# A change to a kernel

A Trainium2 kernel in raw Bass. Each change is traced through the code before it is run; then its result is given, and at the end why.

## The inputs

From the reference program:

~~~python
kernel_name = 'mk_decoder_postln_d1_seqx_r4_7d43ac'
~~~

The reference program's inputs, by name, type and shape:

~~~text
x: float32 [32, 256, 256]
ctx_1024: float32 [32, 256, 256]
mask_BxSxS2_bf0: bool [32, 256, 256]
L0_attn_lmlg: float32 [256]
L0_attn_theta: float32 [256]
L0_attn_last_conv_init: float32 [256]
L0_xattn_Wq: float32 [256, 256]
L0_xattn_bq: float32 [256]
L0_xattn_Wk: float32 [256, 256]
L0_xattn_bk: float32 [256]
L0_xattn_Wv: float32 [256, 256]
L0_xattn_bv: float32 [256]
L0_xattn_ln_g: float32 [256]
L0_xattn_ln_b: float32 [256]
L0_ffn_scale: float32 [256]
L0_ffn_centroids: float32 [8, 256]
L0_ffn_up_w: float32 [8, 256, 1024]
L0_ffn_down_w: float32 [8, 512, 256]
~~~

## The kernel

This version passes the check below. Parts that the changes do not touch are left out, as marked.

~~~python
import numpy as np
import concourse.bass as bass
from concourse import mybir
from contextlib import ExitStack
F32 = mybir.dt.float32
F32R = mybir.dt.float32r
BF16 = mybir.dt.bfloat16
U32 = mybir.dt.uint32
I32 = mybir.dt.int32
ALU = mybir.AluOpType
ACT = mybir.ActivationFunctionType
AX = mybir.AxisListType
P = 128
SEQ, TOK, C = 32, 256, 256
NCH = C // P
NTC = TOK // P
H = 16
DH = C // H
HPC = H // NCH
E, HID = 8, 512
HCH = HID // P
UPW, DNW = NCH * 2 * HID, HCH * C
LN_EPS, RMS_EPS = 1e-5, 1e-6
ROWW = C + 2
CAP = SEQ * TOK + P
PAD = E * CAP
NTILES = SEQ * TOK // P + E - 1
# ... lines 28 to 34 left out
HI_AT = {(SEQ - 3, 14): (0,), (SEQ - 2, 4): (1,), (SEQ - 2, 8): (4,), (SEQ - 1, 1): (2,), (SEQ - 1, 6): (3,)}
LO_AT = {(SEQ - 2, 3): (0,), (SEQ - 2, 10): (1,), (SEQ - 1, 3): (4,), (SEQ - 1, 8): (2,), (SEQ - 1, 13): (3,)}
# ... lines 37 to 41 left out
STACK = 3 * DH
AUG = STACK + 1
# ... lines 44 to 47 left out
class Item:
# ... lines 49 to 61 left out
    def edge(self):
        return not 5 <= self.k < SEQ - 3
    def within(self, lo, hi):
        return self.runtime or lo <= self.k < hi
def build(nc, x, ctx_in, lmlg, theta, last_conv, Wq, bq, Wk, bk, Wv, bv, ln_g, ln_b, ffn_scale, centroids, up_w, down_w, out):
    stack = ExitStack()
    with stack:
        def sb(name, shape, dt=F32):
            return stack.enter_context(nc.sbuf_tensor(name, shape, dt))
        def bank(name, scope=stack):
            return scope.enter_context(nc.psum_tensor(name, [P, 512], F32))
        def sem(name):
            return stack.enter_context(nc.semaphore(name))
        q_dram = nc.dram_tensor("q_pieces", (2, NCH, 2, P, TOK), F32)
        k_dram = nc.dram_tensor("k_pieces", (2, NCH, 2, P, TOK), F32)
        m_dram = nc.dram_tensor("neg_max", (2, 2, HPC, TOK), F32)
        buckets = nc.dram_tensor("buckets", (PAD + P, ROWW), F32)
        up_sb = sb("up_sb", [P, E * UPW], F32R)
        ident = sb("ident", [P, P])
        scale_bc = sb("scale_bc", [P, C])
        neg_half = sb("neg_half", [P, 1])
        filled = sb("filled", [P, E])
        pad_row = sb("pad_row", [P, ROWW])
        tile_row = sb("tile_row", [1, NTILES], I32)
        tile_up = sb("tile_up", [1, NTILES], I32)
        tile_dn = sb("tile_dn", [1, NTILES], I32)
        tail_row = sb("tail_row", [1, E], I32)
        base = sb("base", [1, E])
        tno = sb("tno", [1, NTILES])
        scan = sb("scan", [1, 2, 2 * E])
        first = sb("first", [1, 3, E + 1])
        first_end, first_no, first_rows = first[:, 0], first[:, 1], first[:, 2]
        phase1 = ExitStack()
        def sb1(name, shape, dt=F32):
            return phase1.enter_context(nc.sbuf_tensor(name, shape, dt))
        state = sb1("state", [P, 2, NTC, C])
        by_re = sb1("by_re", [P, 2, NTC, C])
        xt = sb1("xt", [P, 2, NTC, C])
        ct = sb1("ct", [P, 2, NTC, C])
        x1T = sb1("x1T", [P, NCH, TOK])
        ctT = sb1("ctT", [P, NCH, TOK])
        q32 = sb1("q32", [P, NCH, TOK])
        k32 = sb1("k32", [P, NCH, TOK])
        q_hi = sb1("q_hi", [P, NCH, TOK], F32R)
        q_lo = sb1("q_lo", [P, NCH, TOK], F32R)
        k_hi = sb1("k_hi", [P, NCH, TOK], F32R)
        k_lo = sb1("k_lo", [P, NCH, TOK], F32R)
        wq_sb = sb1("wq_sb", [P, NCH, C])
        wk_sb = sb1("wk_sb", [P, NCH, C])
# ... lines 111 to 120 stand in the diff
        o = sb1("o", [P, NTC, C])
        oq = sb1("oq", [P, NTC, C])
        y1, y2 = o, oq
        xnT = sb1("xnT", [P, NCH, TOK])
        xw = sb1("xw", [P, NTC, C])
# ... lines 126 to 138 left out
        ones_bf = sb1("ones_bf", [P, P], BF16)
        before = sb1("before", [P, P], BF16)
# ... lines 141 to 144 left out
        neg_max = sb1("neg_max_sb", [P, 2, NTC, H])
        nm_row = sb1("nm_row", [HPC, TOK], F32R)
# ... lines 147 to 151 left out
        rden = sb1("rden", [P, NTC, H])
# ... lines 153 to 158 left out
        row = sb1("row", [P, 2, NTC, ROWW])
# ... lines 160 to 169 left out
        ids = sb1("ids", [P, SEQ, NTC], I32)
        S_ps = [bank("S0", phase1), bank("S1", phase1)]
        T_ps = [bank("T0", phase1), bank("T1", phase1)]
        O_ps = bank("O", phase1)
        M_ps = [bank(n, phase1) for n in ("M0", "M1", "M2")]
        phase1.close()
# ... lines 176 to 183 stand in the diff
        names = """angles_in past_in params fill setup_pool setup_dve setup_act setup_pe pads ups ident_ok
            x_in0 x_in1 ctx_in0 ctx_in1 conv u_ok ln1 rstd1 x1_ok x1T_pe x1T_ok ctT_pe ctT_ok
            q_pe q_ok k_pe k_ok q_cut k_cut v_pe v_ok q_out0 q_out1 k_out0 k_out1 stack0 stack1 s_pe max_ok
            negT neg_ok neg_out neg_in0 neg_in1 t_pe exp_ok pv o_ev x_pe o_ok qn_pe qn_ok oq_ok lnx rstdx
            x1b_ok y_ok ln2 rstd2 x2_ok rms xw_ok offset nx_ok xnT_pe xnT_ok dist_pe pick rank_pe slot_ok
            id_ok scat0 scat1 pool_waits sp_waits dve_waits"""
        s = {n: sem(n) for n in names.split()}
        x_in, ctx_in_s, q_out, k_out, stack_in = ([s[a + "0"], s[a + "1"]] for a in ("x_in", "ctx_in", "q_out", "k_out", "stack"))
        neg_in, scat = [s["neg_in0"], s["neg_in1"]], [s["scat0"], s["scat1"]]
        def wait(eng, name, item, per=1, j=None):
            if not item.runtime and item.k >= SEQ:
                item, j = Item(0, SEQ - 1), per
# ... lines 196 to 204 left out
        def wait_ring(eng, sm, item, ring, per):
            if not item.runtime:
                while item.k >= SEQ:
# ... lines 208 to 212 left out
        def steps(eng, body, end=SEQ):
            for n in range(-2, end):
                body(Item(0, n))
        def active(item):
            return item.within(0, SEQ)
        x_v = x.rearrange("n (c p) d -> p (n c) d", p=P)
        c_v = ctx_in.rearrange("n (c p) d -> p (n c) d", p=P)
        def bcast(v):
            return v.rearrange("(a n) -> a n", a=1).to_broadcast([P, C])
        def experts():
            RING = 4
# ... lines 224 to 238 stand in the diff
            skip = sb2("skip", [1, E])
            owned = sb2("owned", [1, NTILES])
            row_f = sb2("row_f", [1, 2, NTILES])
            eno_f = sb2("eno_f", [1, NTILES])
            past_e = sb2("past_early", [1, EARLY, E])
            picked_e = sb2("picked_early", [1, EARLY, E])
            st3 = sb2("st3", [P, 6])
            mv3 = sb2("mv3", [P, 2])
            rs3 = sb2("rs3", [P, 2])
            token = sb2("token", [P, 2], U32)
            XT_ps, A_ps, G_ps, GT_ps, Y_ps = (bank(n) for n in ("XT", "A", "G", "GT", "Y"))
            tile_in = [z[f"tile{r}"] for r in range(RING)]
# ... lines 251 to 278 left out
            def is_step(t, k):
                return not t.runtime and t.k == k
            def active(item):
                return item.within(0, NTILES)
# ... lines 283 to 289 stand in the diff
                    wait(sp, "y_pe", d - 2)
                    r = sp.value_load(tile_dn[0:1, bass.ds(d.times(1), 1)], min_val=0, max_val=(E - 1) * HCH)
                    sp.dma_start(dn_sb[:, d.mod(2)].rearrange("p (o n) -> p o n", o=HCH), dn_v[:, bass.ds(r, HCH), :]).then_inc(dn_in[d.mod(2)], 16)
                def step(t):
# ... lines 294 to 296 left out
                    if is_step(n, EARLY):
                        sp.wait_ge(s["pads"], 16)
                        for p in range(2):
                            sp.wait_ge(scat[p], 16 * NTC * SEQ // 2)
                        sp.wait_ge(z["tails"], 16 * E)
                        sp.wait_ge(z["table"], TABLE)
                    if active(n):
                        if n.runtime or n.k >= RING:
                            wait(sp, "token_ok", n - RING)
# ... lines 306 to 317 stand in the diff
                    sp.wait_ge(scat[p], 16 * NTC * ((SEQ - 2 - p) // 2))
                steps(sp, step)
                for p in range(2):
                    sp.wait_ge(sent[p], 16 * ((NTILES + 1 - p) // 2))
            def gpsimd(pool, between):
                g = nc.gpsimd
                def step(t):
                    m, f = t - 1, t - 2
                    if active(f):
                        wait(pool, "res_ok", f)
                        wait(pool, "token_ok", f)
                        g.indirect_dma_start(out=out_rows, out_offset=bass.IndirectOffsetOnAxis(ap=token[:, f.mod(2):f.mod(2) + 1], axis=0),
                                             in_=res[:, f.mod(2), :], in_offset=None, bounds_check=SEQ * TOK - 1,
                                             oob_is_err=False).then_inc(sent[f.mod(2)], 16)
                    if active(m):
                        wait(pool, "ln3", m, 2)
                        g.tensor_scalar(rs3[:, 0:1], mv3[:, 1:2], LN_EPS, None, ALU.add).then_inc(z["rstd3"], 1)
                        wait(pool, "rstd3", m, 2, 1)
                        g.tensor_tensor(rs3[:, 1:2], rs3[:, 0:1], neg_half[:, :], ALU.pow).then_inc(z["rstd3"], 1)
                    between(t)
# ... lines 338 to 344 stand in the diff
                        wait(act, "gT_pe", m)
                        wait(act, "y_pe", m - 2)
                        a_.activation(gT[:, m.mod(2)], GT_ps[:, :], ACT.Copy).then_inc(z["gT_ok"], 1)
                    if active(t):
                        wait(act, "g_pe", t)
                        wait(act, "gated_ok", m)
                        a_.activation(gate[:, :], G_ps[:, :], ACT.Silu).then_inc(z["gate_ok"], 1)
                    if active(n):
# ... lines 353 to 358 stand in the diff
                t_ = nc.tensor
                def up(ps, xT, off):
                    terms = [(w, src, c) for c in range(NCH) for w, src in ((0, up_hi), (0, up_sb), (1, up_hi))]
                    for k, (w, src, c) in enumerate(terms):
                        last = t_.matmul(ps[:, :], xT[:, w, c * P:(c + 1) * P], src[:, bass.ds(off + c * 2 * HID, HID)],
                                         start=(k == 0), stop=(k == len(terms) - 1))
                    return last
                def step(t):
                    m, n = t - 1, t + 1
                    if active(m):
                        wait(pe, "gated_ok", m)
                        wait(pe, "gT_ok", m - 1)
                        for c in range(HCH):
                            last = t_.transpose(GT_ps[:, c * P:(c + 1) * P], gated[:, c * P:(c + 1) * P], ident[:, :])
                        last.then_inc(z["gT_pe"], 1)
                    if is_step(t, 0):
# ... lines 375 to 377 left out
                    if is_step(t, EARLY):
                        pe.wait_ge(z["table"], TABLE)
                    if active(t):
                        off = pe.value_load(tile_up[0:1, bass.ds(t.times(1), 1)], min_val=0, max_val=(E - 1) * UPW)
                        wait(pe, "xsT_lo", t)
                        wait(pe, "gate_ok", m)
                        up(G_ps, xsT[:, t.mod(2)], off + HID).then_inc(z["g_pe"], 1)
                    if active(n):
                        wait(pe, "xs_ok", n)
                        wait(pe, "xsT_lo", t)
                        for c in range(NCH):
                            last = t_.transpose(XT_ps[:, c * P:(c + 1) * P], xs[:, c * P:(c + 1) * P], ident[:, :])
                        last.then_inc(z["xsT_pe"], 1)
# ... lines 391 to 393 left out
                    if active(m):
# ... lines 395 to 397 left out
                        for c in range(HCH):
                            last = t_.matmul(Y_ps[:, 0:C], gT[:, m.mod(2), c * P:(c + 1) * P], dn_sb[:, m.mod(2), c * C:(c + 1) * C],
                                             start=(c == 0), stop=(c == HCH - 1))
                        last.then_inc(z["y_pe"], 1)
                    between(t)
                steps(pe, step)
            def early_table(dve):
# ... lines 405 to 412 left out
                wait_full = Item(0, SEQ - 4)
                dve.wait_ge(s["slot_ok"], wait_full.times(SLOT, 4))
                setup(v.tensor_tensor(count[:, :], filled[0:1, :], base[:, :], ALU.subtract))
# ... lines 416 to 424 left out
                setup(v.tensor_tensor(past_e[:, :, :], tno[:, 0:EARLY].unsqueeze(2).to_broadcast(every),
                                      first_end[:, 1:E + 1].unsqueeze(1).to_broadcast(every), ALU.is_ge))
                setup(v.tensor_reduce(eno_f[:, 0:EARLY], past_e[:, :, :], AX.X, ALU.add))
                setup(v.tensor_tensor(picked_e[:, :, :], past_e[:, :, :], skip[:, :].unsqueeze(1).to_broadcast(every), ALU.mult))
# ... lines 429 to 431 left out
                setup(v.tensor_scalar(tile_up[:, 0:EARLY], eno_f[:, 0:EARLY], float(E - 1), float(UPW), ALU.min, ALU.mult))
                setup(v.tensor_scalar(tile_dn[:, 0:EARLY], eno_f[:, 0:EARLY], float(E - 1), float(HCH), ALU.min, ALU.mult))
                assert done[0] == EARLY_TABLE
            def vector(dve, between):
# ... lines 436 to 441 left out
                every = [1, MAIN, E]
                row_m, eno_m = row_f[:, :, 0:MAIN], eno_f[:, 0:MAIN]
                def table(part):
                    if part == 0:
                        setup(v.tensor_tensor(count[:, :], filled[0:1, :], base[:, :], ALU.subtract))
# ... lines 447 to 455 left out
                    if part == 1:
                        setup(v.tensor_tensor(past[:, :, :], tno[:, 0:MAIN].unsqueeze(2).to_broadcast(every),
                                              ends.unsqueeze(1).to_broadcast(every), ALU.is_ge))
                        setup(v.tensor_reduce(eno_m, past[:, :, :], AX.X, ALU.add))
                        setup(v.tensor_scalar(tile_up[:, EARLY:NTILES], eno_m, float(E - 1), float(UPW), ALU.min, ALU.mult))
                        setup(v.tensor_scalar(tile_dn[:, EARLY:NTILES], eno_m, float(E - 1), float(HCH), ALU.min, ALU.mult))
                    if part == 2:
                        setup(v.tensor_tensor(picked[:, :, :], past[:, :, :], skip[:, :].unsqueeze(1).to_broadcast(every), ALU.mult))
                        setup(v.tensor_reduce(row_m[:, 0], picked[:, :, :], AX.X, ALU.add))
                        setup(v.scalar_tensor_tensor(row_m[:, 1], tno[:, 0:MAIN], float(P), row_m[:, 0], ALU.mult, ALU.add))
                        setup(v.tensor_scalar(row_m[:, 1], row_m[:, 1], first_rows[:, 0:1], -float(PAD), ALU.add, ALU.add))
                        setup(v.tensor_tensor(owned[:, 0:MAIN], tno[:, 0:MAIN], ends[:, E - 1:E].to_broadcast([1, MAIN]), ALU.is_lt))
                        setup(v.tensor_tensor(row_m[:, 0], row_m[:, 1], owned[:, 0:MAIN], ALU.mult))
                        setup(v.tensor_scalar(tile_row[:, EARLY:NTILES], row_m[:, 0], float(PAD), None, ALU.add))
                        assert done[0] == TABLE
                def step(t):
# ... lines 472 to 480 left out
                    if active(t):
# ... lines 482 to 484 left out
                        v.tensor_tensor(gated[:, :], A_ps[:, :], gate[:, :], ALU.mult).then_inc(z["gated_ok"], 1)
                    nn = t + 2
                    if active(nn):
                        wait_ring(dve, tile_in[nn.mod(RING)], nn, RING, 16)
                        wait(dve, "xsT_pe", n)
                        v.scalar_tensor_tensor(xs[:, :], xr[:, nn.mod(RING), 0:C], xr[:, nn.mod(RING), C:C + 1], scale_bc[:, :],
                                               ALU.mult, ALU.mult).then_inc(z["xs_ok"], 1)
                    if active(m):
                        wait(dve, "y_pe", m)
                        wait(dve, "res_ok", f)
                        v.scalar_tensor_tensor(y[:, :], xr[:, m.mod(RING), 0:C], 2.0, Y_ps[:, 0:C],
# ... lines 496 to 499 left out
                        v.tensor_copy(token[:, m.mod(2):m.mod(2) + 1], xr[:, m.mod(RING), C + 1:C + 2].bitcast(U32)).then_inc(z["token_ok"], 1)
# ... lines 501 to 505 left out
            return sync, gpsimd, scalar, tensor, vector, early_table, is_step
        sync2, gpsimd2, scalar2, tensor2, vector2, early_table, is_step = experts()
        last3 = [Item(0, SEQ - 3), Item(0, SEQ - 2), Item(0, SEQ - 1)]
        with nc.Block() as block:
            @block.sync
            def _(sp):
# ... lines 512 to 523 left out
                def write_neg(item, half):
# ... lines 525 to 527 left out
                    wait(sp, "neg_ok", item, 2, half + 1)
                    wait(sp, neg_in[half], item - 2, 16)
                    sp.dma_start(m_dram[p, half], nm_row[:, :].bitcast(F32)).then_inc(s["neg_out"], 16)
                def read_neg(item, half):
                    if not active(item):
# ... lines 533 to 539 stand in the diff
                        sp.dma_start(dram[item.mod(2), :, w].rearrange("o p t -> p o t"), piece[:, :, :].bitcast(F32))\
                            .then_inc(out[item.mod(2)], 16)
                def read_stack(item, half, st, dram, out, once, twice):
                    if not active(item):
                        return
                    p = item.mod(2)
# ... lines 546 to 560 stand in the diff
                for c in range(NTC):
                    sp.dma_start(state[:, 0, c, :], bcast(last_conv)).then_inc(s["past_in"], 16)
                load_x(Item(0, 0))
                load_context(Item(0, 0))
                load_context(Item(0, 1))
# ... lines 566 to 580 left out
                def ups(e):
                    dst = up_sb[:, e * UPW:(e + 1) * UPW].bitcast(F32).rearrange("p (o n) -> p o n", o=NCH)
                    sp.dma_start(dst, up_w[e].rearrange("(o p) n -> p o n", p=P)).then_inc(s["ups"], 16)
                def step(t):
# ... lines 585 to 591 left out
                    if active(nxt):
                        for half in range(2):
                            wait(sp, stack_in[half], nxt - 2, 64)
# ... lines 595 to 609 left out
                steps(sp, step, SEQ + 1)
                sync2(sp)
            @block.gpsimd
            def _(pool):
                g = nc.gpsimd
                g.memset(ones_bf[:, :], 1.0).then_inc(s["setup_pool"], 1)
                g.memset(ident[:, :], 0.0).then_inc(s["ident_ok"], 1)
                pool.wait_ge(s["ident_ok"], 1)
                g.affine_select(out=ident[:, :], in_=ident[:, :], compare_op=ALU.not_equal, fill=1.0, base=0,
                                pattern=[[-1, P]], channel_multiplier=1).then_inc(s["ident_ok"], 1)
                g.memset(state[:, 1], 0.0).then_inc(s["setup_pool"], 1)
                g.memset(neg_half[:, :], -0.5).then_inc(s["setup_pool"], 1)
# ... lines 622 to 624 left out
                g.iota(ids[:, :, :], pattern=[[TOK, SEQ], [P, NTC]], base=0, channel_multiplier=1).then_inc(s["setup_pool"], 1)
                g.iota(expert_no[:, :, :], pattern=[[0, NTC], [1, E]], base=0, channel_multiplier=0,
                       allow_small_or_imprecise_dtypes=True).then_inc(s["setup_pool"], 1)
                g.iota(filled[:, :], pattern=[[CAP, E]], base=0, channel_multiplier=0,
                       allow_small_or_imprecise_dtypes=True).then_inc(s["setup_pool"], 1)
                g.memset(bv_cut[:, :], 0.0).then_inc(s["setup_pool"], 1)
                kw = dict(allow_small_or_imprecise_dtypes=True, channel_multiplier=0, base=0)
                g.iota(base[:, :], pattern=[[CAP, E]], **kw).then_inc(z["table_pool"], 1)
# ... lines 633 to 636 left out
                g.affine_select(out=before[:, :], in_=before[:, :], compare_op=ALU.is_gt, fill=0.0, base=0,
# ... lines 638 to 644 left out
                re_b = decay_re.unsqueeze(1).to_broadcast([P, NTC, C])
                pair_b = decay[:, :, :].unsqueeze(2).to_broadcast(both)
                def conv_products(item):
# ... lines 648 to 652 left out
                    g.tensor_tensor(by_re[:, :, :, :], state[:, 0].unsqueeze(1).to_broadcast(both), pair_b, ALU.mult).then_inc(s["conv"], 1)
# ... lines 654 to 674 left out
                def rstd(item, ready, per, mv, rs, done):
# ... lines 676 to 680 left out
                    g.tensor_tensor(rs[:, 1], rs[:, 0], neg_half[:, :].to_broadcast([P, NTC]), ALU.pow).then_inc(s[done], 1)
                def rms(item):
# ... lines 683 to 693 left out
                    g.tensor_tensor(row[:, p, :, C], ms2[:, 2], neg_half[:, :].to_broadcast([P, NTC]), ALU.pow).then_inc(s["rms"], 1)
                def weigh(item):
# ... lines 696 to 699 left out
                    g.tensor_tensor(xw[:, :, :], row[:, item.mod(2), :, 0:C], scale_bc[:, :].unsqueeze(1).to_broadcast([P, NTC, C]),
                                    ALU.mult).then_inc(s["xw_ok"], 1)
                def scatter(item):
                    if not active(item):
                        return
                    p = item.mod(2)
                    wait(pool, "slot_ok", item, SLOT)
                    wait(pool, "id_ok", item)
                    wait(pool, "rms", item, 4)
                    for c in range(NTC):
                        g.indirect_dma_start(out=buckets[:, :], out_offset=bass.IndirectOffsetOnAxis(ap=slot[:, p, c:c + 1], axis=0),
                                             in_=row[:, p, c, :], in_offset=None, bounds_check=PAD - 1,
                                             oob_is_err=False).then_inc(scat[p], 16)
                def offset(item):
# ... lines 714 to 717 left out
                    g.tensor_tensor(dist[:, 0], cent_norm[:, :].unsqueeze(1).to_broadcast([P, NTC, E]),
                                    nx[:, :].unsqueeze(2).to_broadcast([P, NTC, E]), ALU.add).then_inc(s["offset"], 1)
# ... lines 720 to 725 left out
                def add_bias(a):
# ... lines 727 to 730 left out
                    g.tensor_tensor(x1[:, a.mod(4)], x1[:, a.mod(4)], b_bc[:, :].unsqueeze(1).to_broadcast([P, NTC, C]),
# ... lines 732 to 736 left out
                def step(t):
# ... lines 738 to 755 left out
                    scatter(b)
# ... lines 757 to 759 left out
                def between(t):
                    i, j, k = last3
                    if is_step(t, -2):
                        weigh(i)
# ... lines 764 to 772 stand in the diff
                    if is_step(t, 0):
                        root_2(k)
                        rms(k)
                        offset(j)
                    if is_step(t, 1):
                        weigh(k)
                    if is_step(t, 2):
                        scatter(j)
                        offset(k)
                    if is_step(t, 4):
                        scatter(k)
# ... lines 784 to 786 left out
            def _(act):
                a_ = nc.scalar
                act.wait_ge(s["setup_pool"], 1)
                a_.activation(v_aug[:, :, :, :].rearrange("p r k w -> p (r k w)"),
                              ones_bf[:, 0:1].to_broadcast([P, 4 * NTC * (H * VW + 32 - VW)]), ACT.Copy).then_inc(s["fill"], 1)
                act.wait_ge(s["angles_in"], 2 * 16)
                a_.activation(lm_t, lm_t, ACT.Exp).then_inc(s["setup_act"], 1)
                act.wait_ge(s["setup_act"], 1)
                a_.activation(decay_re, lm_t, ACT.Exp, scale=-1.0).then_inc(s["setup_act"], 1)
# ... lines 796 to 803 stand in the diff
                    a_.activation(nm_row[:, :], M_ps[b][0:HPC, 0:TOK], ACT.Copy).then_inc(s["neg_ok"], 1)
                def upper(e):
                    if e == 0:
                        act.wait_ge(s["ups"], 16 * E)
                        act.wait_ge(s["u_ok"], SEQ)
                        act.wait_ge(s["conv"], 5 * SEQ)
                    if e == 1:
                        act.wait_ge(s["ctT_pe"], SEQ)
                    if e == 2:
                        act.wait_ge(s["q_pe"], 2 * SEQ)
                        act.wait_ge(s["v_pe"], 2 * SEQ)
                        act.wait_ge(s["qn_pe"], SEQ)
                        act.wait_ge(s["q_cut"], SEQ)
                        act.wait_ge(s["k_cut"], SEQ)
                    if e == 3:
                        for p in range(2):
                            act.wait_ge(q_out[p], 32 * SEQ // 2)
                            act.wait_ge(k_out[p], 32 * SEQ // 2)
# ... lines 822 to 830 stand in the diff
                    wait(act, "pv", item, 4, 2 * pair + 2)
                    if pair == 0:
                        wait(act, "x_pe", item - 1, 2)
                    a_.activation(oT[:, 2 * pair:2 * pair + 2, :].rearrange("p g t -> p (g t)"), O_ps[:, :], ACT.Copy).then_inc(s["o_ev"], 1)
                def copy_context(item):
# ... lines 836 to 839 left out
                    a_.activation(ctT[:, :, :].rearrange("p o t -> p (o t)"), M_ps[0][:, :], ACT.Copy).then_inc(s["ctT_ok"], 1)
                def copy_values(item):
# ... lines 842 to 844 left out
                    wait(act, "pv", item - 4, 4)
                    a_.activation(v_aug[:, item.mod(4), :, 0:H * VW].rearrange("p k (h w) -> p k h w", w=VW)[:, :, :, 0:DH],
                                  M_ps[1][:, :].rearrange("p (k h w) -> p k h w", k=NTC, w=DH), ACT.Relu).then_inc(s["v_ok"], 1)
                def exponentials(prv, h):
                    if not active(prv):
                        return
                    wait(act, "t_pe", prv, H, h + 1)
                    if h % 4 == 0:
                        used = prv.times(4, h // 4 - 1) if h >= 8 else (prv - 1).times(4, h // 4 + 3)
                        wait_value(act, "pv", used)
                    a_.activation(probs[:, h % 8].rearrange("p k t -> p (k t)"), T_ps[h % 2][:, :], ACT.Exp,
                                  scale=DH ** -0.5).then_inc(s["exp_ok"], 1)
                def copy_rows(b, at):
# ... lines 858 to 861 left out
                    a_.activation(xnT[:, :, :].rearrange("p o t -> p (o t)"), M_ps[at][:, :], ACT.Copy).then_inc(s["xnT_ok"], 1)
                def squares(b):
# ... lines 864 to 868 left out
                    for c in range(NTC):
                        if c:
                            wait(act, "nx_ok", b, 2, 1)
                        a_.activation(junk[:, :], xw[:, c], ACT.Square, scale=row[:, b.mod(2), c, C:C + 1],
                                      accum_out=nx[:, c:c + 1]).then_inc(s["nx_ok"], 1)
                def drain():
                    i, j, k = last3
                    for h in range(4):
# ... lines 877 to 883 stand in the diff
                    for h in range(10, 12):
                        exponentials(k, h)
# ... lines 886 to 895 stand in the diff
                        copy_rows(j, 2)
                        squares(j)
                    if is_step(t, 2):
                        squares(k)
                        copy_rows(k, 0)
                def step(t):
                    prv, n, kv, a, b = t - 1, t + 1, t + 2, t - 2, t - 3
                    for h in range(H):
                        if h % 2 == 0:
                            exponentials(prv, h)
                            exponentials(prv, h + 1)
                        if h == 0 and t.k == -2:
                            copy_context(kv)
                        if h == 0:
                            if active(n):
                                wait(act, "x1T_pe", n)
                                wait(act, "q_pe", n - 1, 2)
                                a_.activation(x1T[:, :, :].rearrange("p o t -> p (o t)"), M_ps[0][:, :], ACT.Copy).then_inc(s["x1T_ok"], 1)
                        if h == 14 and active(n):
                            wait(act, "qn_pe", n)
                            wait(act, "oq_ok", n - 4, 2)
                            a_.activation(qn[:, n.mod(4)].rearrange("p c d -> p (c d)"), M_ps[2][:, :], ACT.Copy).then_inc(s["qn_ok"], 1)
# ... lines 918 to 928 left out
                        if h == 3:
                            if active(n):
# ... lines 931 to 933 left out
                                for dst in (q_hi, q32):
                                    for c in range(NCH):
                                        a_.activation(dst[:, c], M_ps[0][:, c * TOK:(c + 1) * TOK], ACT.Relu,
                                                      bias=bq_sb[:, c:c + 1]).then_inc(s["q_ok"], 1)
                        if h == 7 and active(kv):
# ... lines 939 to 941 left out
                            for dst in (k_hi, k32):
                                for c in range(NCH):
                                    a_.activation(dst[:, c], M_ps[1][:, c * TOK:(c + 1) * TOK], ACT.Relu,
# ... lines 945 to 953 left out
                        for e in HI_AT.get((t.k, h), ()):
                            upper(e)
# ... lines 956 to 959 left out
            def _(pe):
                t_ = nc.tensor
                pe.wait_ge(s["ident_ok"], 2)
                def centroid_flip():
                    wait(pe, "qn_ok", Item(0, 0))
                    for c in range(NCH):
                        last = t_.transpose(M_ps[2][:, c * E:(c + 1) * E], cent[:, c * P:(c + 1) * P], ident[0:E, 0:E])
                    last.then_inc(s["setup_pe"], 1)
                def centroid_norms():
                    pe.wait_ge(s["setup_dve"], CENT_SQ)
                    for c in range(NCH):
                        last = t_.matmul(M_ps[2][:, 64:64 + E], ones_r[:, :].bitcast(F32), cent_sq[:, c, :], start=(c == 0), stop=(c == NCH - 1))
                    last.then_inc(s["setup_pe"], 1)
                def flip(dst, src):
                    for oc in range(NCH):
                        for tc in range(NTC):
                            last = t_.transpose(dst[:, oc * TOK + tc * P:oc * TOK + (tc + 1) * P], src[:, tc, oc * P:(oc + 1) * P], ident[:, :])
                    return last
                def neg_flip(item, half, b):
                    wait(pe, "max_ok", item, H, HPC * (half + 1))
                    for c in range(NTC):
                        last = t_.transpose(M_ps[b][0:HPC, c * P:(c + 1) * P], neg_max[:, item.mod(2), c, half * HPC:(half + 1) * HPC], ident[:, :])
                    last.then_inc(s["negT"], 1)
                def weighted_sum(item, grp):
                    wait(pe, "exp_ok", item, H, 4 * grp + 4)
# ... lines 985 to 987 left out
                    for kc in range(NTC):
                        for j in range(4):
                            h = 4 * grp + j
                            last = t_.matmul(O_ps[32 * j:32 * j + 32, (grp % 2) * TOK:(grp % 2 + 1) * TOK],
                                             v_aug[:, item.mod(4), kc, h * VW:h * VW + 32], probs[:, h % 8, kc, :],
                                             start=(kc == 0), stop=(kc == NTC - 1))
                    last.then_inc(s["pv"], 1)
                def project(dst, w, xT, oc):
                    for ic in range(NCH):
                        last = t_.matmul(dst[:, oc * TOK:(oc + 1) * TOK], w[:, ic, oc * P:(oc + 1) * P], xT[:, ic, :],
                                         start=(ic == 0), stop=(ic == NCH - 1))
                    return last
                def values(item, c):
# ... lines 1001 to 1005 left out
                    if c == 0:
                        if item.k == 0:
                            pe.wait_ge(s["setup_dve"], BIAS)
                        t_.matmul(M_ps[1][:, :], ones_bf[:, :], bv_cut[:, :], start=True, stop=False)
                    for ic in range(NCH):
                        last = t_.matmul(M_ps[1][:, c * C:(c + 1) * C], ctT[:, ic, c * P:(c + 1) * P], wv_sb[:, ic, :],
                                         start=False, stop=(c == NTC - 1 and ic == NCH - 1))
                    last.then_inc(s["v_pe"], 1)
# ... lines 1014 to 1022 left out
                def scores(cur, h):
                    if not active(cur):
                        return
                    if h % HPC == 0:
                        wait(pe, stack_in[h // HPC], cur, 64)
# ... lines 1028 to 1035 stand in the diff
                        return
                    if h % HPC == 0:
                        wait(pe, neg_in[h // HPC], prv, 16)
# ... lines 1039 to 1046 stand in the diff
                        last = t_.transpose(M_ps[1 - c][:, g4 * P:(g4 + 1) * P], oT[:, g4, c * P:(c + 1) * P], ident[:, :])
                    last.then_inc(s["x_pe"], 1)
                def distances(b):
                    wait(pe, "xnT_ok", b)
                    for c in range(NTC):
                        for oc in range(NCH):
                            last = t_.matmul(M_ps[2][:, c * E:(c + 1) * E], xnT[:, oc, c * P:(c + 1) * P], centT[:, oc, :],
                                             start=(oc == 0), stop=(oc == NCH - 1))
                    last.then_inc(s["dist_pe"], 1)
                def ranks(b):
                    wait(pe, "pick", b, PICK)
                    r0, r1, tot = 64, 64 + E, 64 + 2 * E
                    t_.matmul(M_ps[2][:, r0:r0 + E], before[:, :], onehot_bf[:, 0, :], start=True, stop=True)
                    t_.matmul(M_ps[2][:, r1:r1 + E], before[:, :], onehot_bf[:, 1, :], start=True, stop=False)
                    t_.matmul(M_ps[2][:, r1:r1 + E], ones_bf[:, :], onehot_bf[:, 0, :], start=False, stop=True)
                    t_.matmul(M_ps[2][:, tot:tot + E], ones_bf[:, :], onehot_bf[:, 0, :], start=True, stop=False)
                    t_.matmul(M_ps[2][:, tot:tot + E], ones_bf[:, :], onehot_bf[:, 1, :], start=False, stop=True)\
# ... lines 1064 to 1102 left out
                def between(t):
                    i, j, k = last3
                    if is_step(t, 0):
                        wait(pe, "slot_ok", i, SLOT)
                        flip_rows(j, 2)
                    if is_step(t, 1):
                        distances(j)
                    if is_step(t, 2):
# ... lines 1111 to 1113 left out
                    if is_step(t, 3):
                        wait(pe, "slot_ok", j, SLOT)
                        distances(k)
                    if is_step(t, 4):
                        ranks(k)
                def step(t):
                    cur, prv, n, kv, a, b = t, t - 1, t + 1, t + 2, t - 2, t - 3
                    for h in range(H):
# ... lines 1122 to 1195 left out
                        if h == 14 and active(n):
# ... lines 1197 to 1203 left out
                            for c in range(NTC):
                                for oc in range(NCH):
                                    last = t_.transpose(M_ps[2][:, c * C + oc * P:c * C + (oc + 1) * P],
                                                        q32[:, oc, c * P:(c + 1) * P], ident[:, :])
                            last.then_inc(s["qn_pe"], 1)
# ... lines 1209 to 1216 left out
            def _(dve):
# ... lines 1218 to 1236 left out
                def first_state():
# ... lines 1238 to 1242 left out
                    v.tensor_tensor(by_re[:, :, :, :], state[:, 0].unsqueeze(1).to_broadcast(both), pair_b, ALU.mult).then_inc(s["conv"], 1)
# ... lines 1244 to 1279 left out
                def stats(item, src, st, name):
                    for c in range(NTC):
                        v.bn_stats(st[:, c], src[:, c]).then_inc(s[name], 1)
                def moments(item, st, mv, name):
                    wait(dve, name, item, 4, 2)
                    dve.sem_inc(s["dve_waits"], 1)
                    for c in range(NTC):
                        v.bn_aggr(mv[:, c], st[:, c]).then_inc(s[name], 1)
                def maxima(cur, h):
                    if not active(cur):
                        return
                    wait(dve, "s_pe", cur, H, h + 1)
# ... lines 1292 to 1295 left out
                def step(t):
# ... lines 1297 to 1299 left out
                    for h in range(H):
# ... lines 1301 to 1384 left out
                        for e in LO_AT.get((t.k, h), ()):
                            lower(e)
                def lower(e):
                    dve.wait_ge(z["up_hi"], PIECES.index(e) + 1)
                    at = slice(e * UPW, (e + 1) * UPW)
                    v.tensor_tensor(up_sb[:, at], up_sb[:, at].bitcast(F32), up_hi[:, at].bitcast(F32), ALU.subtract).then_inc(z["lo_dve"], 1)
# ... lines 1391 to 1416 left out
                    stats(a, y2, st2, "ln2")
                    moments(a, st2, mv2, "ln2")
                def drain():
                    i, j, k = last3
# ... lines 1421 to 1426 stand in the diff
                        gain(j, c)
# ... lines 1428 to 1440 stand in the diff
                        for c in range(NTC):
                            gain(k, c)
                        normed(k)
                    if is_step(t, 1):
# ... lines 1445 to 1447 left out
                    if is_step(t, 2):
                        for n in range(4):
                            slots(j, n)
                    if is_step(t, 3):
                        for n in range(PICK):
                            pick(k, n)
                    if is_step(t, 4):
# ... lines 1455 to 1457 left out
                    if is_step(t, 5):
                        table(1)
                    if is_step(t, 6):
                        table(2)
                def divide(a, c, stage):
                    src = M_ps[1 - c][:, :].rearrange("p (h w) -> p h w", w=32)
                    if stage == 0:
                        wait(dve, "x_pe", a, 2, c + 1)
                        v.reciprocal(rden[:, c], src[:, :, DH]).then_inc(s["o_ok"], 1)
                    else:
                        wait(dve, "o_ok", a, 4, 2 * c + 1)
                        v.tensor_tensor(o[:, c].rearrange("p (h w) -> p h w", w=DH), src[:, :, 0:DH],
                                        rden[:, c].unsqueeze(2).to_broadcast([P, H, DH]), ALU.mult).then_inc(s["o_ok"], 1)
                def add_queries(a, c):
# ... lines 1472 to 1474 left out
                    v.tensor_tensor(oq[:, c].rearrange("p (o h w) -> p o h w", o=NCH, h=HPC),
                                    o[:, c].rearrange("p (o h w) -> p o h w", o=NCH, h=HPC),
                                    qn[:, a.mod(4), c].rearrange("p (o w h) -> p o h w", o=NCH, h=HPC),
# ... lines 1478 to 1482 left out
                def pick(b, stage):
                    ch = choice[:, :].unsqueeze(2).to_broadcast([P, NTC, E])
# ... lines 1485 to 1494 left out
                    if stage == 2:
                        wait(dve, "pick", b, PICK, 3)
                        v.tensor_tensor(cand[:, 0], dist[:, 1], least[:, :].unsqueeze(2).to_broadcast([P, NTC, E]), ALU.is_gt)\
# ... lines 1498 to 1507 left out
                def slots(b, stage):
                    if stage == 0:
                        wait(dve, "rank_pe", b)
                        wait(dve, "slot_ok", b - 1, SLOT)
                        v.tensor_tensor(place[:, 0], M_ps[2][:, 64:64 + NTC * E].rearrange("p (c e) -> p c e", c=NTC),
                                        filled[:, :].unsqueeze(1).to_broadcast([P, NTC, E]), ALU.add).then_inc(s["slot_ok"], 1)
# ... lines 1514 to 1534 left out
def kernel(**inputs):
# ... lines 1536 to 1539 left out
    for name in _INS:
        a = np.asarray(inputs[name])
        if name in _BY_CHANNEL:
            lead = a.shape[:-1]
            a = a.reshape(*lead, NCH, HPC, DH).swapaxes(-1, -2).reshape(*lead, C)
# ... lines 1545 to 1551 left out
~~~

## The check

Each version is built for the chip and then run in the instruction-level simulator with its race detector on. The run must end, and the outputs must be finite and agree with the reference within bounds. A version can fail by a data race, a semaphore race, a deadlock, NaN or inf, wrong values, a read of memory that it has not written, or a refusal by the build. The simulator fills memory that was never written with NaN and refuses most reads of bytes that still belong to an earlier tile.

## Change 1, to the kernel above

~~~diff
--- before.py
+++ after.py
@@ -111,10 +111,13 @@
         wv_sb = sb1("wv_sb", [P, NCH, C])
         u = sb1("u", [P, NTC, C])
         VW = DH + 1
+        q_st0 = sb1("q_st0", [P, HPC, TOK], F32R)
+        k_st0 = sb1("k_st0", [P, HPC, TOK], F32R)
+        q_st1 = sb1("q_st1", [P, HPC, TOK], F32R)
+        k_st1 = sb1("k_st1", [P, HPC, TOK], F32R)
+        q_st, k_st = [q_st0, q_st1], [k_st0, k_st1]
         probs = sb1("probs", [P, 8, NTC, TOK])
         v_aug = sb1("v_aug", [P, 4, NTC, H * VW + 32 - VW])
-        q_st = sb1("q_st", [P, H, TOK], F32R)
-        k_st = sb1("k_st", [P, H, TOK], F32R)
         x1 = sb1("x1", [P, 4, NTC, C])
         qn = sb1("qn", [P, 4, NTC, C])
         oT = sb1("oT", [P, H // 4, TOK])
@@ -176,8 +179,6 @@
         def sb2(name, shape, dt=F32):
             return stack.enter_context(nc.sbuf_tensor(name, shape, dt))
         up_hi = sb2("up_hi", [P, E * UPW], F32R)
-        sb2("beside_v", [P, 4 * NTC * (H * VW + 32 - VW) - 3 * UPW + 8 * NTC * TOK])
-        dn_sb = sb2("dn_sb", [P, 2, DNW])
         names2 = """dn0 dn1 table_pool early table tails up_hi lo_dve tile0 tile1 tile2 tile3 xs_ok xsT_pe xsT_hi xsT_lo
             g_pe a_pe gate_ok gated_ok gT_pe gT_ok y_pe y2_ok ln3 rstd3 res_ok token_ok sent0 sent1 pool_waits sp_waits dve_waits"""
         z = {n: sem("z_" + n) for n in names2.split()}
@@ -224,15 +225,17 @@
             MAIN = NTILES - EARLY
             xr = sb2("xr", [P, RING, ROWW])
             xs = sb2("xs", [P, C])
+            y = sb2("y", [P, C])
             xsT = sb2("xsT", [P, 2, 2, NCH * P], F32R)
             gate = sb2("gate", [P, HID])
             gated = sb2("gated", [P, HID])
             gT = sb2("gT", [P, 2, HCH * P])
-            y = sb2("y", [P, C])
             res = sb2("res", [P, 2, C])
+            dn_sb = sb2("dn_sb", [P, 2, DNW])
             past = sb2("past", [1, MAIN, E])
             picked = sb2("picked", [1, MAIN, E])
-            sb2("beside_x1", [P, (2 * H * TOK - 2 * DNW - RING * ROWW - C - 4 * NCH * P - 2 * HID - 2 * HCH * P - C - 2 * C) - 2 * MAIN * E])
+            old = HPC * TOK + 8 * NTC * TOK + 4 * NTC * (H * VW + 32 - VW)
+            sb2("beside_x1", [P, old - RING * ROWW - 2 * C - 4 * NCH * P - 2 * HID - 2 * HCH * P - 2 * C - 2 * DNW - 2 * MAIN * E])
             count = sb2("count", [1, E])
             tiles, ends = scan[:, 0, E:2 * E], scan[:, 1, E:2 * E]
             full = sb2("full", [1, E])
@@ -283,7 +286,7 @@
             def sync(sp):
                 def tails(part):
                     sp.wait_ge(z["table"], 2)
-                    for e in range(part * E // 2, (part + 1) * E // 2):
+                    for e in (2 * part, 2 * part + 1):
                         r = sp.value_load(tail_row[0:1, e:e + 1], min_val=0, max_val=PAD - P)
                         sp.dma_start(buckets[bass.ds(r, P), :], pad_row[:, :]).then_inc(z["tails"], 16)
                 def load_down(d):
@@ -306,12 +309,12 @@
                         r = sp.value_load(tile_row[0:1, bass.ds(n.times(1), 1)], min_val=0, max_val=PAD)
                         sp.dma_start(xr[:, n.mod(RING), :], buckets[bass.ds(r, P), :]).then_inc(tile_in[n.mod(RING)], 16)
                     if is_step(n, 1):
+                        sp.wait_ge(s["pv"], 4 * SEQ)
                         load_down(Item(0, 0))
                         load_down(Item(0, 1))
-                    if is_step(n, 7):
-                        tails(0)
-                    if is_step(n, 8):
-                        tails(1)
+                    for part in range(E // 2):
+                        if is_step(n, 8 + part):
+                            tails(part)
                 sp.wait_ge(s["t_pe"], H * SEQ)
                 sp.wait_ge(z["early"], EARLY_TABLE)
                 for p in range(2):
@@ -338,7 +341,6 @@
                 steps(pool, step)
             def scalar(act, between):
                 a_ = nc.scalar
-                a_.activation(gate[0:1, 0:1], neg_half[0:1, :], ACT.Silu)
                 def step(t):
                     m, n = t - 1, t + 1
                     if active(m):
@@ -353,6 +355,8 @@
                         wait(act, "xsT_pe", n)
                         wait(act, "a_pe", n - 2)
                         a_.activation(xsT[:, n.mod(2), 0], XT_ps[:, 0:NCH * P], ACT.Copy).then_inc(z["xsT_hi"], 1)
+                    if is_step(t, -1):
+                        a_.activation(gate[0:1, 0:1], neg_half[0:1, :], ACT.Silu)
                     between(t)
                 steps(act, step)
             def tensor(pe, between):
@@ -533,7 +537,7 @@
                         return
                     p = item.mod(2)
                     wait(sp, "neg_out", item, 32, 16 * half + 16)
-                    sp.dma_start(q_st[64 * p + STACK:64 * p + AUG, half * HPC:(half + 1) * HPC, :].bitcast(F32),
+                    sp.dma_start(q_st[half][64 * p + STACK:64 * p + AUG, :, :].bitcast(F32),
                                  m_dram[p, half:half + 1]).then_inc(neg_in[half], 16)
                 def write_piece(item, dram, w, piece, out):
                     if active(item):
@@ -546,15 +550,14 @@
                     b = 64 * p
                     wait_ring(sp, out[p], item, 2, 32)
                     wait(sp, "t_pe", item - 2, H, HPC * (half + 1))
-                    hs = slice(half * HPC, (half + 1) * HPC)
                     pieces = dram[p, half].rearrange("w (c h) t -> (w c) h t", h=HPC)
-                    sp.dma_start(st[b + once:b + once + DH, hs, :].bitcast(F32), pieces[0:DH]).then_inc(stack_in[half], 16)
-                    sp.dma_start(st[b + twice:b + twice + 2 * DH, hs, :].bitcast(F32), pieces).then_inc(stack_in[half], 16)
+                    sp.dma_start(st[half][b + once:b + once + DH, :, :].bitcast(F32), pieces[0:DH]).then_inc(stack_in[half], 16)
+                    sp.dma_start(st[half][b + twice:b + twice + 2 * DH, :, :].bitcast(F32), pieces).then_inc(stack_in[half], 16)
                 def read_q(item, half):
                     read_stack(item, half, q_st, q_dram, q_out, 0, DH)
                 def read_k(item, half):
                     if item.k == 0:
-                        sp.wait_ge(s["fill"], 2)
+                        sp.wait_ge(s["fill"], 3)
                     read_stack(item, half, k_st, k_dram, k_out, 2 * DH, 0)
                 for dst, src in ((lm_t, lmlg), (th_t, theta)):
                     sp.dma_start(dst, bcast(src)).then_inc(s["angles_in"], 16)
@@ -764,9 +767,9 @@
                         add_bias(j)
                         offset(i)
                         root_x(j)
+                        scatter(i)
                         root_2(j)
                         rms(j)
-                        scatter(i)
                         weigh(j)
                         add_bias(k)
                         root_x(k)
@@ -796,8 +799,9 @@
                 act.wait_ge(s["setup_dve"], 8)
                 a_.activation(trig[:, 0], angle, ACT.Sin).then_inc(s["setup_act"], 1)
                 a_.activation(trig[:, 1], angle2, ACT.Sin).then_inc(s["setup_act"], 1)
-                a_.activation(k_st[:, :, :].rearrange("p h t -> p (h t)"),
-                              ones_bf[:, 0:1].to_broadcast([P, H * TOK]), ACT.Copy).then_inc(s["fill"], 1)
+                for half in range(2):
+                    a_.activation(k_st[half][:, :, :].rearrange("p h t -> p (h t)"),
+                                  ones_bf[:, 0:1].to_broadcast([P, HPC * TOK]), ACT.Copy).then_inc(s["fill"], 1)
                 def neg_round(item, half, b):
                     wait(act, "negT", item, 2, half + 1)
                     wait_value(act, "neg_out", item.times(32, 16 * half))
@@ -822,9 +826,9 @@
                     if e == 4:
                         act.wait_ge(s["x1_ok"], 2 * SEQ)
                     if e == 5:
-                        act.wait_ge(s["pv"], 4 * SEQ - 1)
-                    if e == 6:
-                        act.wait_ge(s["pv"], 4 * SEQ)
+                        act.wait_ge(s["t_pe"], H * SEQ - HPC)
+                    if e == 7:
+                        act.wait_ge(s["t_pe"], H * SEQ)
                     at = slice(e * UPW, (e + 1) * UPW)
                     a_.activation(up_hi[:, at], up_sb[:, at].bitcast(F32), ACT.Copy).then_inc(z["up_hi"], 1)
                 def copy_sums(item, pair):
@@ -877,7 +881,11 @@
                         exponentials(k, h)
                     neg_round(k, 1, 2)
                     copy_sums(j, 1)
-                    for h in range(4, 10):
+                    for h in range(4, 8):
+                        exponentials(k, h)
+                    upper(5)
+                    upper(6)
+                    for h in range(8, 10):
                         exponentials(k, h)
                     copy_sums(k, 0)
                     copy_rows(i, 2)
@@ -886,10 +894,8 @@
                     squares(i)
                     for h in range(12, 16):
                         exponentials(k, h)
-                    upper(5)
+                    upper(7)
                     copy_sums(k, 1)
-                    upper(6)
-                    upper(7)
                 def between(t):
                     i, j, k = last3
                     if is_step(t, 0):
@@ -1028,8 +1034,8 @@
                     wait_value(pe, "max_ok", cur.times(H, h - 1))
                     base = 64 * cur.mod(2)
                     for c in range(NTC):
-                        last = t_.matmul(S_ps[h % 2][:, c * TOK:(c + 1) * TOK], q_st[base:base + STACK, h, c * P:(c + 1) * P],
-                                         k_st[base:base + STACK, h, :], start=True, stop=True)
+                        last = t_.matmul(S_ps[h % 2][:, c * TOK:(c + 1) * TOK], q_st[h // HPC][base:base + STACK, h % HPC, c * P:(c + 1) * P],
+                                         k_st[h // HPC][base:base + STACK, h % HPC, :], start=True, stop=True)
                     last.then_inc(s["s_pe"], 1)
                 def transposed_scores(prv, h):
                     if not active(prv):
@@ -1039,8 +1045,8 @@
                     wait_value(pe, "exp_ok", prv.times(H, h - 1))
                     base = 64 * prv.mod(2)
                     for c in range(NTC):
-                        last = t_.matmul(T_ps[h % 2][:, c * TOK:(c + 1) * TOK], k_st[base:base + AUG, h, c * P:(c + 1) * P],
-                                         q_st[base:base + AUG, h, :], start=True, stop=True)
+                        last = t_.matmul(T_ps[h % 2][:, c * TOK:(c + 1) * TOK], k_st[h // HPC][base:base + AUG, h % HPC, c * P:(c + 1) * P],
+                                         q_st[h // HPC][base:base + AUG, h % HPC, :], start=True, stop=True)
                     last.then_inc(s["t_pe"], 1)
                 def flip_sums(a, c):
                     for g4 in range(H // 4):
@@ -1421,6 +1427,7 @@
                     early_table(dve)
                     write_rows(i)
                     attended(j)
+                    lower(5)
                     for n in range(PICK):
                         pick(i, n)
                     for c in range(NTC):
@@ -1428,13 +1435,12 @@
                     for n in range(4):
                         slots(i, n)
                     normed(j)
-                    lower(5)
+                    lower(6)
                 def between(t, table):
                     i, j, k = last3
                     if is_step(t, -2):
-                        lower(6)
+                        lower(7)
                     if is_step(t, -1):
-                        lower(7)
                         write_rows(j)
                         attended(k)
                     if is_step(t, 0):
~~~

### Trace

1. The hunks in order.
- Phase-1 layout: `q_st`, `k_st` become four F32R buffers `q_st0,k_st0,q_st1,k_st1`, placed before `probs`.
- Phase-2 layout: `beside_v` goes, `dn_sb` and `y` move, and `beside_x1` is resized from `old`.
- SP: `tails` runs in four parts at n = 8..11. `load_down` gains a wait on `pv`.
- ACT: the one-element Silu into `gate` moves to t = -1.
- SP stack reads and the negative row use `st[half]`. `read_k` waits for `fill` 3.
- Pool: `scatter(i)` goes ahead of `root_2(j)`.
- ACT: two fills; `upper(5)` and `(7)` get new waits, and `upper(5)`, `(6)` and `(7)` new places.
- PE: the score operands are indexed by `h // HPC` and `h % HPC`.
- DVE: `lower(5..7)` move earlier or by one place.

2. Layout in fp32 elements per partition. Phase 1 up to `u`: four of 1024, eight of 512 (x1T to k_lo), four of 512 (wq, wk, wv, u) = 10240 = 5·2048. Each new stack half is 8·256 = 2048 = `UPW`. So `up_hi` pieces 5, 6, 7 lie exactly on `q_st0`, `k_st0`, `q_st1`. Offset 16384 starts `k_st1` (2048), then `probs` (8·2·256 = 4096), then `v_aug` (4·2·287 = 2296): `old` = 8440.
Phase 2 from 16384: xr 0–1032, xs to 1288, y to 1544, xsT to 2568, gate to 3080, gated to 3592, gT to 4616, res to 5128, dn_sb to 7176, then past and picked. The filler is 8440 − 7176 − 16·MAIN = 1264 − 16·MAIN. MAIN is at most 71 (1136), so it is positive. `count` starts at 24824. The old order gives 16384 + 248 + 8192 = 24824 too, so later buffers keep their place.

3. Does `upper(5)` overwrite stack data still being read? It waits `t_pe >= 512 − 8 = 504`: heads 0–7 of item 31 are done, and they are the last readers of `q_st0` and `k_st0`, because PE completes matmuls in order and `scores` of item 31 precede them. `upper(6)` follows on the same queue. `upper(7)` waits 512 and covers `q_st1`. The DMA writers are ordered through PE's `stack_in` and `neg_in` waits. Closed by the two `t_pe` waits. On ACT they come after `exponentials(k, 7)` and `(k, 15)`, which already wait for 504 and 512, so no new blocking arises.

4. Can `lower(5)` before `pick(i)` close a cycle? It waits for `up_hi` of piece 5, after ACT's `exponentials(k, 4..7)`. Those need PE's T matmuls. Could PE want `pick(i)` before head 7? `pick(i)` needs distances of i, which need `copy_rows(i, 2)`, which ACT issues after `exponentials(k, 9)`. A PE stream wanting `pick(i)` before head 7 would already hang the version above. `attended(j)`, which ACT and PE may need, stays ahead. No cycle. `lower(6)` and `lower(7)` wait on `upper` calls that lie in ACT's drain. The order in `PIECES` is left out; HI order 0,1,4,2,3 then 5,6,7 is unchanged.

5. `xr` lies in `k_st1`: SP still waits `t_pe, H * SEQ` before its steps. `xs` follows `tile_in`, `y` follows `y_pe`. `xsT` crosses into `probs` at 2048: ACT writes it after `copy_sums(k, 1)`, which waited all four `pv` of item 31, total 128. The DVE writes of `gated` and `res` follow PE results later on the in-order PE queue. `past` and `picked` (in `v_aug`) are written from t = 5, after `attended(k)` needed `x_pe`, hence `pv`.

6. `dn_sb` spans 5128–7176, over `probs` and `v_aug`. The new `sp.wait_ge(s["pv"], 4 * SEQ)` stands ahead of both first loads; 128 means every weighted sum is finished. `pv` needs nothing from SP after its `t_pe` wait. Closed.

7. Tails: parts 0..3 give experts (0,1),(2,3),(4,5),(6,7), all eight, 128 increments. `is_step(n, EARLY)` waits `16 * E` on the same SP queue, above the tails in the step. With EARLY at 9, 10 or 11 this would hang; at 12 or more it is satisfied. EARLY is left out. The old filler, 1016 − 16·MAIN, forces MAIN ≤ 63, hence EARLY ≥ 8, and the old tails at n = 8 force at least 9. The printed lines go no further. The table wait of 2 at n = 8: load 8 needs `token_ok` of tile 4, reached at DVE t = 5, after the table start at t = 4.

8. Fill: `v_aug` 1 plus two halves = 3, and `read_k` of item 0 waits 3. Every k half is filled with ones before its DMA, so row 48 is written. The `q_st` row 48 comes from the neg DMA, [1, 8, 256] on both sides. PE slices `h // 8, h % 8`: h = 0 gives (0,0), h = 7 gives (0,7), h = 8 gives (1,0), h = 15 gives (1,7). Start partitions remain 0 and 64.

9. `scatter(i)` now precedes `root_2(j)`. It needs `slots(i)`, which DVE issues after `gain(j)` and before `normed(j)`. `root_2(j)` needs `normed(j)`, so `slots(i)` had to precede it anyway. `rms` of i is older. The place where `id_ok` is incremented is left out.

10. The Silu dummy writes `gate[0:1, 0:1]`, now over `probs`. At t = -1 ACT is past all `pv`, so the old reads are over. The next write of `gate` is at t = 0 on the same engine, after `wait(act, "g_pe", 0)`. Is that write-after-write ordered? Formerly the dummy preceded the `xsT_hi` activation, whose increment led to `g_pe`. Now it follows that activation, carries no increment, and `between(-1)` adds nothing on ACT, so only ACT's queue orders the pair. The Trainium skill's page on PSUM calls the ScalarE queue strict FIFO; the first write is one element, and no reader of the dummy exists. The page on ScalarE also says back-to-back ACTIVATEs overlap by about 93 ns, but `g_pe` for tile 0 needs the lower half of `xsT` and a full matmul group in between. `squares` does put a wait between two writes of `junk`, so strictness here cannot be excluded.

11. Weighing: the overlays agree to the element, and every reused region has a wait naming its last reader. Two risks remain: the unincremented dummy ahead of the first `gate` write, and the value of EARLY against n = 11. Neither is shown to fail. The riskiest new access is `dn_sb` over `probs` and `v_aug`, closed by `sp.wait_ge(s["pv"], 4 * SEQ)`. The forecast is that the check is passed, with a race on `gate` or a hang at EARLY as the alternatives.

Verdict before the run: it passes the check (chance of passing: 66 in 100).

### Result

The version failed with a data race.

~~~text
RaceCondition: Single-core race (core 0)
WRITE(gate) without proper synchronization with prior op WRITE(gate) which is Activation instruction #1131, but this WRITE is only synchronized with Activation instructions through #1130.
Prior Instruction I-7006 : ACT Activation out=[dt.float32@gate_set:[[512, 1], [1, 1]]] in=[dt.float32@neg_half_set:[[1, 1], [1, 1]], 0, 1, 0] func=ActivationFunctionType.Silu 
Current Instruction I-7008 : ACT Activation wait:S[z_g_pe]>=1 out=[dt.float32@gate_set:[[512, 128], [1, 512]]] in=[dt.float32@G_set:[[512, 128], [1, 512]], 0, 1, 0] func=ActivationFunctionType.Silu  update:S[z_gate_ok]++1
~~~

## Trying a fix

Step 10 names the pair: #1131 (I-7006) is the unincremented Silu dummy into `gate`, and I-7008's wait `z_g_pe >= 1` covers Activation only through #1130, likely the `xsT_hi` copy. Issuing the dummy before that copy puts it under `xsT_hi`'s increment, still at t = -1.

~~~diff
--- before.py
+++ after.py
@@ -355,7 +355,7 @@
                         wait(act, "xsT_pe", n)
                         wait(act, "a_pe", n - 2)
+                        if is_step(t, -1):
+                            a_.activation(gate[0:1, 0:1], neg_half[0:1, :], ACT.Silu)
                         a_.activation(xsT[:, n.mod(2), 0], XT_ps[:, 0:NCH * P], ACT.Copy).then_inc(z["xsT_hi"], 1)
-                    if is_step(t, -1):
-                        a_.activation(gate[0:1, 0:1], neg_half[0:1, :], ACT.Silu)
                     between(t)
                 steps(act, step)
~~~

The dummy now precedes the first `xsT_hi` increment, which reaches the `gate` write through `xsT_lo` and `g_pe`. It still follows `copy_sums(k, 1)`, whose `pv` wait covers the old reads of `probs`. No count or space total changes. What remains is a fault that the race hid: the tails at n = 11 against the left-out `EARLY`, or another overlay. Neither is shown to fail, so passing is likelier than not. Chance of passing: 79 in 100.

The patched version passed the check.

The run confirms that the dummy ahead of the `xsT_hi` copy is covered; it was not run on a chip. The patch cures the fault: the existing increment now follows both activations, with no new wait or count. The change's t = -1 stays. The forecast's link from `xsT_hi` through `xsT_lo` rests on left-out lines, and so does the place of these ACT steps after `copy_sums(k, 1)`, since the calls of `drain` and `scalar2` are not printed. An increment on the dummy, with a wait for it before the next `gate` write, would order the pair as well.

## Why change 1 failed

The rule comes from the message: for the detector, two ACT writes to the same bytes need synchronization between them (a wait or an explicit drain), and order on ACT's queue does not count. Before the change the dummy stood ahead of `steps(act, step)`, so the later increment of `xsT_hi` covered it.

For the chip this is unclear: strict FIFO favours the right order, but does not settle when one activation's write lands relative to the next one's.

The trace in hindsight. Step 10 reached the exact pair and asked the right question, noting that the dummy "carries no increment" and that "only ACT's queue orders the pair". It then leaned on strict FIFO, on the small size of the write and on a matmul group in between. None of these is a semaphore, and the matmuls start from `xsT_hi`, which was issued before the dummy, so they say nothing about its completion. That nobody reads the dummy is no help against a write after a write.

The printed code held the checker's habit: `squares` places `wait(act, "nx_ok", b, 2, 1)` between two ACT writes of `junk`. Step 10 cited it and still left the matter open, and step 11 ranked the race as an alternative to passing. It was certain on every schedule, since ACT makes no increment after the dummy and before the next `gate` write.

The second risk named, a hang of the four tail parts against EARLY in step 7, is not a fault: the patched version keeps those lines and passed.

To carry over. When an instruction without an increment is moved, check which later increment on its engine now covers it before the next access to the same bytes. For this race detector, order on ACT's queue alone does not separate two writes.
